# A change to a kernel

A Trainium2 kernel in raw Bass. Each change is traced through the code before it is run; then its result is given, and at the end why.

## The inputs

The reference program's inputs, by name, type and shape:

~~~text
x: float32 [1, 2048, 256]
ctx_1024: float32 [1, 1601, 256]
g_xattn: float32 [1]
g_ffn: float32 [1]
L0_xattn_Wq: float32 [256, 32]
L0_xattn_bq: float32 [32]
L0_xattn_Wk: float32 [256, 32]
L0_xattn_bk: float32 [32]
L0_xattn_Wv: float32 [256, 32]
L0_xattn_bv: float32 [32]
L0_xattn_Wo: float32 [32, 256]
L0_xattn_bo: float32 [256]
L0_ffn_router_w: float32 [256, 8]
L0_ffn_router_b: float32 [8]
L0_ffn_w1: float32 [8, 256, 1024]
L0_ffn_b1: float32 [8, 1024]
L0_ffn_w2: float32 [8, 1024, 256]
L0_ffn_b2: float32 [8, 256]
~~~

## The kernel

This version passes the check below. Parts that the changes do not touch are left out, as marked.

~~~python
from contextlib import ExitStack
import numpy as np
import concourse.bass as bass
from concourse import mybir
F32 = mybir.dt.float32
F32R = mybir.dt.float32r
BF16 = mybir.dt.bfloat16
F16 = mybir.dt.float16
I32 = mybir.dt.int32
U32 = mybir.dt.uint32
ALU = mybir.AluOpType
ACT = mybir.ActivationFunctionType
AX = mybir.AxisListType
P = 128
S = 2048
D = 256
KEYS = 1601
NH = 8
HD = 4
E = 8
TOPK = 512
FF = 1024
EPS = 1e-5
SCALE = 1.0 / np.sqrt(np.float32(D / NH))
QT = S // P
NC = 4
CT = QT // NC
CW = CT * P
NKT = -(-KEYS // P)
FULLKT = KEYS // P
KREST = KEYS - FULLKT * P
HG = 4
NG = NH // HG
KB = [(0, 512), (512, 512), (1024, 512), (1536, KREST)]
NKB = len(KB) * NG
MAXW = 401
MAXSTEP = 400
HALVES = CT * HG * 2
KROW_M = 24
BITS = 30
BIG = 4096.0
KD = D // P
NF = FF // P
NT = TOPK // P
C_ID, C_SEL, C_LOW, C_GRP = 0, 128, 256, 384
C_MASK = 512
C_HEAD = 517
C_PT = 521
C_ONE = C_PT + 2 * QT
C_ALL = C_ONE + 128
C_IOTA = C_ALL
C_END = C_IOTA + TOPK
def constants():
    c = np.zeros((P, C_END), np.float32)
    r = np.arange(P)
    c[:, C_ID:C_ID + P] = np.eye(P)
    c[:, C_SEL:C_SEL + P] = (r[:, None] == 32 * (r[None, :] // 32) + HD)
    c[:, C_LOW:C_LOW + P] = r[:, None] < r[None, :]
    c[:, C_GRP:C_GRP + P] = (r[:, None] // QT) == (r[None, :] // QT)
    part = (r % 32) // HD
    q_part = np.array([0, 0, 1, 1, 0, 2, 0, 0])[part]
    k_part = np.array([0, 1, 0, 1, 2, 0, 0, 0])[part]
    c[:, C_MASK + 0] = -1.0 * (q_part >= 1)
    c[:, C_MASK + 1] = -1.0 * (q_part >= 2)
    c[:, C_MASK + 2] = -1.0 * (k_part >= 1)
    c[:, C_MASK + 3] = -1.0 * (k_part >= 2)
    c[:, C_MASK + 4] = (r % 32 == KROW_M) | (r % 32 == KROW_M + 1)
    for hh in range(HG):
        c[:, C_HEAD + hh] = r // 32 == hh
    c[:, C_PT:C_PT + 2 * QT:2] = r[:, None]
    c[:, C_PT + 1:C_PT + 2 * QT:2] = np.arange(QT)[None, :]
    c[:, C_ONE:C_ONE + P] = 1.0
    c[:, C_IOTA:] = np.arange(TOPK)[None, :]
    bits = np.broadcast_to((1 << np.arange(BITS - 1, -1, -1)).astype(np.int32), (P, BITS))
    return c, np.ascontiguousarray(bits)
def build(nc, x, ctxt, g_x, g_f, Wq, bq, Wk, bk, Wv, bv, Wo, bo, rw, rb, w1, b1, w2, b2, cf, cbits, out, x2d):
    x_v = x.rearrange("o (p t) d -> (o p) t d", t=QT)
    out_v = out.rearrange("o (p t) d -> (o p) t d", t=QT)
    out_rows = out.rearrange("o s d -> (o s) d")
# ... lines 80 to 84 left out
    with es:
        def sb(name, shape, dt=F32):
            return es.enter_context(nc.sbuf_tensor(name, shape, dt))
        def sem(name):
            return es.enter_context(nc.semaphore(name))
        cst = sb("cst", [P, C_END])
        bits = sb("bits", [P, BITS], I32)
        ident = cst[:, C_ID:C_ID + P]
        ident_bf = sb("ident_bf", [P, P], BF16)
        low_bf = sb("low_bf", [P, P], BF16)
        grp_bf = sb("grp_bf", [P, P], BF16)
# ... lines 96 to 103 left out
        w2raw = sb("w2raw", [P, NF, D])
        w1h = sb("w1h", [P, KD, FF], F32R)
        w1l = sb("w1l", [P, KD, FF], F32R)
        w2h = sb("w2h", [P, NF, D], F32R)
        w2l = sb("w2l", [P, NF, D], F32R)
        arena = ExitStack()
        def ar(name, shape, dt=F32):
            return arena.enter_context(nc.sbuf_tensor(name, shape, dt))
# ... lines 112 to 149 left out
        with nc.sbuf_tensor("ctx_sb", [P, NKT, D], F32) as ctx_sb, nc.sbuf_tensor("ctxT", [P, KD, KEYS], F32) as ctxT:
# ... lines 151 to 156 left out
        toks = sb("toks", [P, NT, D])
# ... lines 158 to 160 left out
        h1h = sb("h1h", [P, NF, TOPK], F32R)
# ... lines 162 to 167 left out
        rsum = sb("rsum", [P, QT])
        score = sb("score", [P, E, QT])
        scoreT = sb("scoreT", [P, P])
        ge = sb("ge", [P, P])
        cand = sb("cand", [P, 1], I32)
        thr = sb("thr", [P, 1], I32)
        met = sb("met", [P, 1])
        cnt = sb("cnt", [P, 1], BF16)
        dthr = sb("dthr", [P, P])
        gteq = sb("gteq", [P, 2, E * QT], BF16)
        onesw = sb("onesw", [P, 2 * E * QT])
# ... lines 179 to 188 left out
        gall = sb("gall", [P, E, NT])
        idx_new = sb("idx_new", [P, NT], U32)
        idx_get = sb("idx_get", [P, NT], U32)
        idx_put = sb("idx_put", [P, NT], U32)
        ps = es.enter_context(nc.psum_tensor("ps", [P, 8, 512], F32))
        PV, JOB = 6, 7
        job = ps[:, JOB, :]
        s_cst, s_wts, s_gate, s_rwts, s_b1, s_b2 = [sem(n) for n in ("consts_in", "weights_in", "gates_in", "router_in", "b1_in", "b2_in")]
# ... lines 197 to 214 left out
        s_dve = sem("vector_chain")
        s_rd, s_re, s_sct, s_cnt, s_tot, s_dthr, s_thrb, s_gteq, s_rank, s_pos = [sem(n) for n in (
            "router_shifted", "router_exp", "score_transposed", "tile_counts", "expert_counts", "threshold_diag",
            "threshold_spread", "above_and_equal", "ranks", "positions")]
        s_score = sem("router_scores")
        s_oh, s_sl, s_slt, s_idx, s_idxt = [sem(n) for n in ("onehots", "slots", "slots_taken", "indices", "indices_taken")]
        s_ip, s_ig = sem("put_indices"), sem("get_indices")
        s_gat, s_tr, s_th, s_tl = sem("rows_gathered"), sem("rows_transposed"), sem("rows_high"), sem("rows_low")
        s_w1in, s_w2in, s_w1h, s_w1l, s_w2h, s_w2l = [sem(n) for n in ("w1_in", "w2_in", "w1_high", "w1_low", "w2_high", "w2_low")]
        s_W1, s_hf, s_hh, s_hl = sem("up_done"), sem("h_ready"), sem("h_high"), sem("h_low")
        s_W2, s_bi, s_eo, s_put = sem("down_done"), sem("b2_added"), sem("expert_out"), sem("rows_added")
        block = es.enter_context(nc.Block())
        def kt_rows(kt):
            return P if kt < FULLKT else KREST
        def at_least(eng, s, n):
            if isinstance(n, int) and n <= 0:
                return
            eng.wait_ge(s, n)
        def apart(eng, s, n):
            at_least(eng, s, n)
            if not isinstance(n, int):
                eng.nop(nofuse=True)
        MS = NKT - 2
        def halves_of(kt):
            return range(HALVES * min(kt, MS) // MS, HALVES * min(kt + 1, MS) // MS)
        @block.sync
        def _(sp):
            sp.sem_inc(s_x2st, 16)
            sp.dma_start(cst[:, :], cf).then_inc(s_cst, 16)
            for j in range(3):
                sp.dma_start(ctx_sb[:, 4 * j:4 * j + 4, :], ctx_v[:, 4 * j:4 * j + 4, :]).then_inc(s_ctx[j], 16)
            sp.dma_start(ctx_sb[0:KREST, FULLKT, :], ctxt[0, FULLKT * P:KEYS, :]).then_inc(s_ctx[3], 16)
            for t, w in ((wk_sb, Wk), (wq_sb, Wq), (wv_sb, Wv)):
                sp.dma_start(t[:, :, :], w.rearrange("(k p) n -> p k n", p=P)).then_inc(s_wts, 16)
            for j, b in enumerate((bq, bk, bv)):
                sp.dma_start(bias_sb[0:1, 32 * j:32 * j + 32], b.rearrange("(o n) -> o n", o=1)).then_inc(s_wts, 16)
            for c in range(NC):
                sp.dma_start(xs[:, CT * c:CT * c + CT, :], x_v[:, CT * c:CT * c + CT, :]).then_inc(s_x[c], 16)
            for j, g in enumerate((g_x, g_f)):
                sp.dma_start(gates[:, j:j + 1], g.partition_broadcast(P)).then_inc(s_gate, 16)
            sp.dma_start(bob[:, :], bo.partition_broadcast(P)).then_inc(s_gate, 16)
            sp.wait_ge(s_zero, 1)
            for h in range(NH):
                hh = h % HG
                sp.dma_start(wo_r[32 * hh:32 * hh + HD, h // HG, :], Wo[HD * h:HD * h + HD, :]).then_inc(s_rwts, 16)
            sp.dma_start(rw_sb[:, :, :], rw.rearrange("(k p) e -> p k e", p=P)).then_inc(s_rwts, 16)
            sp.dma_start(rb_sb[:, :], rb.rearrange("(e o) -> e o", o=1)).then_inc(s_rwts, 16)
            sp.dma_start(bits[:, :], cbits).then_inc(s_rwts, 16)
            sp.dma_start(b1_sb[:, :], b1.rearrange("e (f p) -> (e f) p", p=P)).then_inc(s_b1, 16)
            sp.dma_start(b2b[:, :, :], b2.rearrange("e h -> (e h)").partition_broadcast(P)).then_inc(s_b2, 16)
            sp.dma_start(w1raw[:, :, :], w1_v[:, 0, :, :]).then_inc(s_w1in, 16)
            sp.dma_start(w2raw[:, :, :], w2_v[:, 0, :, :]).then_inc(s_w2in, 16)
            with sp.Fori(0, NC) as c:
                sp.wait_ge(s_x1, 2 * c + 2)
                sp.dma_start(out_v[:, bass.ts(c, CT), :], xs[:, bass.ts(c, CT), :]).then_inc(s_out1, 16)
                sp.wait_ge(s_x2, c + 1)
                sp.dma_start(x2_v[:, bass.ts(c, CT), :], x2[:, :, :]).then_inc(s_x2st, 16)
            with sp.Fori(1, E) as e:
                sp.wait_ge(s_w1h, e)
                sp.wait_ge(s_w1l, e)
                sp.dma_start(w1raw[:, :, :], w1_v[:, bass.ds(e, 1), :, :]).then_inc(s_w1in, 16)
                sp.wait_ge(s_w2h, e)
                sp.wait_ge(s_w2l, e)
                sp.dma_start(w2raw[:, :, :], w2_v[:, bass.ds(e, 1), :, :]).then_inc(s_w2in, 16)
            sp.wait_ge(s_out1, 16 * NC)
            sp.wait_ge(s_x2st, 16 * (NC + 1))
            sp.wait_ge(s_put, 16 * NT * E)
        @block.gpsimd
        def _(pool):
# ... lines 284 to 286 left out
            nc.gpsimd.memset(wkr[:, :, :, :], 0.0)
            nc.gpsimd.memset(bqkr[:, :, :], 0.0).then_inc(s_zero, 1)
            nc.gpsimd.memset(mparts[:, :, :, :], 0.0).then_inc(s_zero, 1)
            nc.gpsimd.memset(vp[:, :, :, :, :], 0.0).then_inc(s_zero, 1)
            def rstd(c, mv, rs, s_mv, s_ve, s_rs):
                apart(pool, s_mv, c + 1)
                nc.gpsimd.tensor_scalar(rs[:, :], mv[:, :, 1], EPS, None, ALU.add).then_inc(s_ve, 1)
                apart(pool, s_ve, c + 1)
                nc.gpsimd.tensor_tensor(rs[:, :], rs[:, :], mhalfp[:, :], ALU.pow).then_inc(s_rs, 1)
            def add_bo(c):
                apart(pool, s_xn, c + 1)
                nc.gpsimd.tensor_tensor(xs[:, bass.ts(c, CT), :], xs[:, bass.ts(c, CT), :],
                                        bob[:, :].unsqueeze(1).to_broadcast([P, CT, D]), ALU.add).then_inc(s_xb, 1)
            rstd(0, mv1, rstd1, s_mv1, s_ve1, s_rs1)
            pool.wait_ge(s_bob, 1)
            add_bo(0)
            def chunk(i, last, first):
                if not last:
                    rstd(i + 1, mv1, rstd1, s_mv1, s_ve1, s_rs1)
                    add_bo(i + 1)
                if not first:
                    rstd(i - 1, mv2, rstd2, s_mv2, s_ve2, s_rs2)
# ... lines 309 to 312 left out
            rstd(NC - 1, mv2, rstd2, s_mv2, s_ve2, s_rs2)
            def w1_low(e):
                pool.wait_ge(s_w1h, e + 1)
                nc.gpsimd.tensor_tensor(w1l[:, :, :], w1raw[:, :, :], w1h[:, :, :].bitcast(F32), ALU.subtract).then_inc(s_w1l, 1)
            def w2_low(e):
                pool.wait_ge(s_w2h, e + 1)
                nc.gpsimd.tensor_tensor(w2l[:, :, :], w2raw[:, :, :], w2h[:, :, :].bitcast(F32), ALU.subtract).then_inc(s_w2l, 1)
            def gather(e):
                pool.wait_ge(s_idx, e + 1)
                nc.gpsimd.tensor_copy(idx_get[:, :], idx_new[:, :]).then_inc(s_ig, 1)
                pool.wait_ge(s_ig, e + 1)
                for t in range(NT):
                    nc.gpsimd.indirect_dma_start(
                        out=toks[:, t, :], out_offset=None, in_=x2d,
                        in_offset=bass.IndirectOffsetOnAxis(ap=idx_get[:, t:t + 1], axis=0)).then_inc(s_gat, 16)
            def scatter(e):
                for t in range(NT):
                    apart(pool, s_eo, NT * e + t + 1)
                    nc.gpsimd.indirect_dma_start(
                        out=out_rows, out_offset=bass.IndirectOffsetOnAxis(ap=idx_put[:, t:t + 1], axis=0),
                        in_=eo[:, t, :], in_offset=None, compute_op=ALU.add).then_inc(s_put, 16)
            w1_low(0)
            pool.wait_ge(s_x2st, 16 * (NC + 1))
            gather(0)
            w2_low(0)
            pool.wait_ge(s_out1, 16 * NC)
            def expert(e):
                pool.wait_ge(s_idx, e + 2)
                at_least(pool, s_put, 16 * NT * e)
                apart(pool, s_gat, 16 * NT * (e + 1))
                nc.gpsimd.tensor_copy(idx_put[:, :], idx_get[:, :]).then_inc(s_ip, 1)
                apart(pool, s_ip, e + 1)
                nc.gpsimd.tensor_copy(idx_get[:, :], idx_new[:, :]).then_inc(s_ig, 1)
                pool.wait_ge(s_ig, e + 2)
                apart(pool, s_tr, KD * (e + 1))
                for t in range(NT):
                    nc.gpsimd.indirect_dma_start(
                        out=toks[:, t, :], out_offset=None, in_=x2d,
                        in_offset=bass.IndirectOffsetOnAxis(ap=idx_get[:, t:t + 1], axis=0)).then_inc(s_gat, 16)
                w1_low(e + 1)
                scatter(e)
                w2_low(e + 1)
            expert(0)
            with pool.Fori(1, E - 1) as e:
                expert(e)
            pool.wait_ge(s_put, 16 * NT * (E - 1))
            nc.gpsimd.tensor_copy(idx_put[:, :], idx_get[:, :]).then_inc(s_ip, 1)
            pool.wait_ge(s_ip, E)
            scatter(E - 1)
        @block.scalar
        def _(act):
            act.wait_ge(s_gate, 48)
            nc.scalar.activation(tg[:, :], gates[:, :], ACT.Tanh).then_inc(s_tg, 1)
            def take(dst, src, s):
                return nc.scalar.activation(dst, src, ACT.Copy).then_inc(s, 1)
            def qk_bias(n, g, w, col, bank, s_ready, cnt_ready):
                act.wait_ge(s_ready, cnt_ready)
                at_least(act, s_rows, n - 1)
                nc.scalar.activation(xf[:, g, 0:w], ps[:, bank, 0:w], ACT.Identity,
                                     bias=biasqk[:, col:col + 1]).then_inc(s_xf, 1)
            for j in range(4):
                for k in range(KD):
# ... lines 375 to 383 left out
            def take_T(c):
                for k in range(KD):
                    act.wait_ge(s_T, KD * c + k + 1)
                    take(xnT[:, k, :], job, s_Tt)
# ... lines 388 to 390 left out
            def exps(c, g, kt, i0):
                w = kt_rows(kt)
                step = NKT * (2 * c + g) + kt
                par = (NKT * g + kt) % 2
                for hh in range(HG):
                    act.wait_ge(s_sc, HG * step + hh + 1)
                    if hh == 0:
                        at_least(act, s_pv, step - 1)
                    nc.scalar.activation(probs[0:w, par, hh, :], ps[0:w, hh % 2, :], ACT.Exp,
                                         scale=float(SCALE)).then_inc(s_ex, 1)
            def take_o(u, g):
                act.wait_ge(s_pv, NKT * (u + 1))
                take(osb[:, g, :], ps[:, PV, :], s_o)
            def take_X(c):
                for k in range(KD):
                    act.wait_ge(s_X, KD * c + k + 1)
                    take(x2T[:, k, :], job, s_Xt)
            def take_R(c):
                act.wait_ge(s_R, c + 1)
                nc.scalar.activation(lgT[:, :], ps[0:E, JOB, :], ACT.Identity, bias=rb_sb[:, :]).then_inc(s_lgT, 1)
# ... lines 411 to 436 left out
            take_o(2 * NC - 1, 1)
            def w1_high(e):
                act.wait_ge(s_w1in, 16 * (e + 1))
                take(w1h[:, :, :], w1raw[:, :, :], s_w1h)
            def w2_high(e):
                act.wait_ge(s_w2in, 16 * (e + 1))
                take(w2h[:, :, :], w2raw[:, :, :], s_w2h)
            take_X(NC - 1)
            take_R(NC - 1)
            act.wait_ge(s_rd, 1)
            nc.scalar.activation(rex[:, :, :], rex[:, :, :], ACT.Exp).then_inc(s_re, 1)
            w1_high(0)
            w2_high(0)
            def rows_high(e):
                for k in range(KD):
                    act.wait_ge(s_tr, KD * e + k + 1)
                    take(tokh[:, k, :], ps[:, 1 + k, :], s_th)
            rows_high(0)
            def expert(e, more):
                for f in range(NF):
                    n = NF * e + f
                    bank = 3 + f % 2
                    act.wait_ge(s_W1, n + 1)
                    at_least(act, s_hl, n - 1)
                    bias = b1T[:, bass.ds(n, 1)]
                    nc.scalar.activation(hf[:, f % 2, :], ps[:, bank, :], ACT.Relu, bias=bias).then_inc(s_hf, 1)
                    nc.scalar.activation(h1h[:, f, :], ps[:, bank, :], ACT.Relu, bias=bias).then_inc(s_hh, 1)
                    if f == 1:
                        if not (isinstance(e, int) and e == 0):
                            w2_high(e)
                if more:
                    rows_high(e + 1)
                    w1_high(e + 1)
                for t in range(NT):
                    n = NT * e + t
                    act.wait_ge(s_bi, n + 1)
                    if t == 0:
                        at_least(act, s_put, 16 * NT * e)
                    nc.scalar.activation(eo[:, t, :], biased[:, t % 2, :], ACT.Copy,
                                         scale=gall[:, bass.ds(e, 1), t]).then_inc(s_eo, 1)
            expert(0, True)
            with act.Fori(1, E - 1) as e:
# ... lines 479 to 481 left out
        def _(dve):
            chain = [0]
            def link(ins):
                chain[0] += 1
                ins.then_inc(s_dve, 1)
                dve.wait_ge(s_dve, chain[0])
            dve.wait_ge(s_cst, 16)
            nc.vector.tensor_copy(ident_bf[:, :], ident)
# ... lines 490 to 511 left out
            def ln_stats(c, src, st, mv, s_st, s_mv):
                for t in range(CT):
                    last = nc.vector.bn_stats(st[:, t, :], src(t))
                last.then_inc(s_st, 1)
                apart(dve, s_st, c + 1)
                for t in range(CT):
                    last = nc.vector.bn_aggr(mv[:, t, :], st[:, t, :])
                last.then_inc(s_mv, 1)
            def ln_apply(c, src, dst, mv, rs, s_rs, s_done):
                dve.wait_ge(s_rs, c + 1)
                for t in range(CT):
                    last = nc.vector.tensor_scalar(dst[:, t, :], src(t), mv[:, t, 0:1], rs[:, t:t + 1], ALU.subtract, ALU.mult)
                last.then_inc(s_done, 1)
            def xs_tile(c):
                return lambda t: xs[:, bass.ds(CT * c + t, 1), :]
            def ln1_stats(c):
                ln_stats(c, xs_tile(c), stats1, mv1, s_st1, s_mv1)
            def ln1_apply(c):
                at_least(dve, s_T, KD * c)
                ln_apply(c, xs_tile(c), xn, mv1, rstd1, s_rs1, s_xn)
            def ln2_stats(c):
                apart(dve, s_x1, 2 * c + 2)
                ln_stats(c, xs_tile(c), stats2, mv2, s_st2, s_mv2)
            def ln2_apply(c):
                dve.wait_ge(s_x2st, 16 * (c + 1))
                ln_apply(c, xs_tile(c), x2, mv2, rstd2, s_rs2, s_x2)
            def split(n, half, w, mask, dst):
                dve.wait_ge(s_xf, n + 1)
                src = xf[:, half, 0:w]
                nc.vector.tensor_copy(c1[:, 0:w], src).then_inc(s_c1, 1)
                dve.wait_ge(s_c1, n + 1)
                nc.vector.scalar_tensor_tensor(t1[:, 0:w], c1[:, 0:w], cst[:, C_MASK + mask:C_MASK + mask + 1], src,
                                               ALU.mult, ALU.add).then_inc(s_t1, 1)
                dve.wait_ge(s_t1, n + 1)
                nc.vector.tensor_copy(c2[:, 0:w], t1[:, 0:w]).then_inc(s_c2, 1)
                dve.wait_ge(s_c2, n + 1)
                nc.vector.scalar_tensor_tensor(dst, c2[:, 0:w], cst[:, C_MASK + mask + 1:C_MASK + mask + 2], t1[:, 0:w],
                                               ALU.mult, ALU.add).then_inc(s_rows, 1)
# ... lines 550 to 566 left out
            def max_half(u, j):
                dve.wait_ge(s_mm, HALVES * u + j + 1)
                b = 2 + 2 * (j % 2)
                nc.vector.tensor_reduce(mhalf[:, j:j + 1], ps[:, b:b + 2, 0:MAXW], AX.XY, ALU.max).then_inc(s_mr, 1)
            def max_parts(u):
                dve.wait_ge(s_mr, HALVES * (u + 1))
                nc.vector.tensor_reduce(nmax[:, :], mhalf[:, :].rearrange("p (n h) -> p n h", h=2), AX.X, ALU.max,
                                        negate=True).then_inc(s_nm, 1)
                dve.wait_ge(s_nm, u + 1)
                at_least(dve, s_mpl, u)
                nm = nmax[:, :].rearrange("p (t h) -> p t h", h=HG)
                nc.vector.tensor_copy(mparts[:, :, :, KROW_M], nm).then_inc(s_mhi, 1)
                dve.wait_ge(s_mhi, u + 1)
                nc.vector.tensor_tensor(mparts[:, :, :, KROW_M + 1], nm, mparts[:, :, :, KROW_M], ALU.subtract).then_inc(s_mp, 1)
            def q_full(u, c, g):
                dve.wait_ge(s_mpl, u + 1)
                at_least(dve, s_sc, HG * NKT * (u - 1))
                nc.vector.tensor_tensor(qfull[:, g, :], job, qrows[:, g, bass.ts(c, CW)], ALU.add).then_inc(s_qf, 1)
            def normalise(u, c, g):
                dve.wait_ge(s_S, u + 1)
                nc.vector.reciprocal(rec[:, :], job).then_inc(s_rec, 1)
                dve.wait_ge(s_rec, u + 1)
                nc.vector.tensor_tensor(onT[:, g, :], osb[:, g, :], rec[:, :], ALU.mult).then_inc(s_on, 1)
            def residual(c, j):
                dve.wait_ge(s_W, 2 * c + j + 1)
                dve.wait_ge(s_xb, c + 1)
                rows = xs[:, bass.ds(CT * c + 2 * j, 2), :]
                nc.vector.scalar_tensor_tensor(rows, job.rearrange("p (t d) -> p t d", t=2), tg[:, 0:1], rows,
                                               ALU.mult, ALU.add).then_inc(s_x1, 1)
            def take_L(c):
                dve.wait_ge(s_L, c + 1)
                nc.vector.tensor_copy(lg[:, bass.ts(c, CT), :], job[:, 0:CT * E].rearrange("p (t e) -> p t e", e=E)).then_inc(s_lg, 1)
# ... lines 599 to 653 left out
            dve.wait_ge(s_b1p, 1)
            nc.vector.tensor_copy(b1T[:, :], ps[:, 2, 0:E * NF]).then_inc(s_b1t, 1)
            take_L(c)
            dve.wait_ge(s_lg, NC)
# ... lines 658 to 660 left out
            nc.vector.tensor_tensor(rex[:, :, :], lg[:, :, :], rmax[:, :].unsqueeze(2).to_broadcast([P, QT, E]),
                                    ALU.subtract).then_inc(s_rd, 1)
            nc.vector.memset(thr[:, :], 0)
            nc.vector.memset(onesw[:, :], 1.0)
            nc.vector.tensor_copy(dat[:, :, :, 0:2], cst[:, C_PT:C_PT + 2 * QT].rearrange("p (t j) -> p t j", j=2)
                                  .unsqueeze(1).to_broadcast([P, E, QT, 2]))
            dve.wait_ge(s_re, 1)
            link(nc.vector.tensor_reduce(rsum[:, :], rex[:, :, :], AX.X, ALU.add))
            link(nc.vector.reciprocal(rsum[:, :], rsum[:, :]))
            nc.vector.tensor_tensor(score[:, :, :], rex[:, :, :].rearrange("p t e -> p e t"),
                                    rsum[:, :].unsqueeze(1).to_broadcast([P, E, QT]), ALU.mult).then_inc(s_score, 1)
            dve.wait_ge(s_sct, 1)
            link(nc.vector.tensor_copy(scoreT[:, :], ps[:, 0, 0:P]))
            base = chain[0]
            with dve.Fori(0, BITS) as b:
                nc.vector.tensor_tensor(cand[:, :], thr[:, :], bits[:, bass.ds(b, 1)], ALU.bitwise_or).then_inc(s_dve, 1)
                dve.wait_ge(s_dve, base + 3 * b + 1)
                nc.vector.tensor_scalar(ge[:, :], scoreT[:, :], cand[:, :].bitcast(F32), None, ALU.is_ge, ALU.add,
                                        accum_out=cnt[:, :]).then_inc(s_cnt, 1)
                dve.wait_ge(s_tot, b + 1)
                nc.vector.scalar_tensor_tensor(met[:, :], ps[:, 1, 0:1], float(TOPK), cand[:, :].bitcast(F32),
                                               ALU.is_ge, ALU.mult).then_inc(s_dve, 1)
                dve.wait_ge(s_dve, base + 3 * b + 2)
                nc.vector.tensor_tensor(thr[:, :].bitcast(F32), thr[:, :].bitcast(F32), met[:, :], ALU.max).then_inc(s_dve, 1)
                dve.wait_ge(s_dve, base + 3 * b + 3)
            chain[0] = base + 3 * BITS
            nc.vector.tensor_scalar(dthr[:, :], ident, thr[:, :].bitcast(F32), None, ALU.mult).then_inc(s_dthr, 1)
            dve.wait_ge(s_thrb, 1)
            sc_flat = score[:, :, :].rearrange("p e t -> p (e t)")
# ... lines 690 to 712 left out
            def onehots(e, ts):
                for t in ts:
                    if t == 0:
                        at_least(dve, s_sl, e)
                    ins = nc.vector.tensor_scalar(onehot[:, t, :], iota_h[:, :], pos[:, bass.ds(QT * e + t, 1)], None, ALU.is_equal)
                    if t == QT - 1:
                        ins.then_inc(s_oh, 1)
            s_slot = s_dve
            ch = chain[0]
            def slots(e):
                dve.wait_ge(s_sl, e + 1)
                nc.vector.tensor_copy(slot[:, :, :], ps[:, 0, 0:5 * NT].rearrange("p (t j) -> p t j", j=5)).then_inc(s_slt, 1)
                dve.wait_ge(s_slt, e + 1)
                at_least(dve, s_ig, e)
                nc.vector.scalar_tensor_tensor(idx_new[:, :], slot[:, :, 0], float(QT), slot[:, :, 1], ALU.mult, ALU.add).then_inc(s_idx, 1)
                nc.vector.tensor_tensor(gsum[:, :], slot[:, :, 2], slot[:, :, 3], ALU.add).then_inc(s_dve, 1)
                dve.wait_ge(s_dve, ch + 2 * e + 1)
                nc.vector.tensor_tensor(gsum[:, :], gsum[:, :], slot[:, :, 4], ALU.add).then_inc(s_dve, 1)
                dve.wait_ge(s_dve, ch + 2 * e + 2)
                nc.vector.tensor_scalar(gall[:, bass.ds(e, 1), :], gsum[:, :].unsqueeze(1), tg[:, 1:2], None, ALU.mult)
            def rows_low(e):
                for k in range(KD):
                    dve.wait_ge(s_th, KD * e + k + 1)
                    nc.vector.tensor_tensor(tokl[:, k, :], ps[:, 1 + k, :], tokh[:, k, :].bitcast(F32), ALU.subtract).then_inc(s_tl, 1)
# ... lines 737 to 742 left out
            def expert(e, more, more2):
                for f in range(NF):
                    n = NF * e + f
                    dve.wait_ge(s_hh, n + 1)
                    nc.vector.tensor_tensor(h1l[:, f, :], hf[:, f % 2, :], h1h[:, f, :].bitcast(F32), ALU.subtract).then_inc(s_hl, 1)
                    if more2:
                        onehots(e + 2, (2 * f, 2 * f + 1))
                if more:
                    rows_low(e + 1)
                if more2:
                    slots(e + 2)
                for t in range(NT):
                    n = NT * e + t
                    dve.wait_ge(s_W2, n + 1)
                    at_least(dve, s_eo, n - 1)
                    nc.vector.tensor_tensor(biased[:, t % 2, :].unsqueeze(1), ps[:, 5 + t % 2, 0:D].unsqueeze(1),
                                            b2b[:, bass.ds(e, 1), :], ALU.add).then_inc(s_bi, 1)
            expert(0, True, True)
            with dve.Fori(1, E - 2) as e:
# ... lines 762 to 765 left out
        def _(pe):
# ... lines 767 to 771 left out
            def k_project(j, g):
                lo, w = KB[j]
                n = NG * j + g
                pe.wait_ge(s_ctt, KD * (j + 1))
                at_least(pe, s_xf, n - 1)
                for k in range(KD):
                    last = mm(ps[:, 4 + g, 0:w], wkr[:, k, g, :], ctxT[:, k, lo:lo + w], start=(k == 0), stop=(k == KD - 1))
                last.then_inc(s_kp, 1)
            def transpose_xn(c, k):
                pe.wait_ge(s_xn, c + 1)
                for t in range(CT):
                    last = nc.tensor.transpose(job[:, P * t:P * t + P], xn[:, t, P * k:P * k + P], ident)
                last.then_inc(s_T, 1)
            def q_project(c, g):
                pe.wait_ge(s_Tt, KD * (c + 1))
                for k in range(KD):
                    last = mm(job, wqr[:, k, g, :], xnT[:, k, :], start=(k == 0), stop=(k == KD - 1))
                last.then_inc(s_Q, 1)
# ... lines 790 to 818 left out
            def max_scores(u, c, g, j):
                t, hh, half = j // (2 * HG), (j // 2) % HG, j % 2
                if j == 0:
                    pe.wait_ge(s_rows, NKB + u + 1)
                at_least(pe, s_mr, HALVES * u + j - 1)
                q = qrows[:, g, bass.ds(CW * c + P * t, P)]
                for b in range(2):
                    lo = MAXSTEP * (2 * half + b)
                    last = mm(ps[:, 2 + 2 * (j % 2) + b, 0:MAXW], q, kpad[:, HG * g + hh, lo:lo + MAXW], start=True, stop=True)
                last.then_inc(s_mm, 1)
            def place_max(u):
                pe.wait_ge(s_mp, u + 1)
                for t in range(CT):
                    last = mm(job[:, P * t:P * t + P], mparts[:, t, :, :].rearrange("p h r -> p (h r)"), ident_bf[:, :], start=True, stop=True)
                last.then_inc(s_mpl, 1)
            def pv(step, c, g, kt):
                w = kt_rows(kt)
                par = (NKT * g + kt) % 2
                pe.wait_ge(s_ex, HG * (step + 1))
                if kt == 0:
                    at_least(pe, s_o, 2 * c + g)
                for hh in range(HG):
                    last = mm(ps[32 * hh:32 * hh + 32, PV, :], vp[0:w, kt, g, hh, :], probs[0:w, par, hh, :],
                              start=(kt == 0), stop=(kt == NKT - 1))
                last.then_inc(s_pv, 1)
            def spread_sums(u, g):
                pe.wait_ge(s_o, u + 1)
                mm(job, cst[:, C_SEL:C_SEL + P], osb[:, g, :], start=True, stop=True).then_inc(s_S, 1)
            def wo(c, j):
                if j == 0:
                    pe.wait_ge(s_on, 2 * c + 2)
                for t in range(2):
                    for g in range(NG):
                        a = P * (2 * j + t)
                        last = mm(job[:, D * t:D * t + D], onT[:, g, a:a + P], wo_r[:, g, :], start=(g == 0), stop=(g == NG - 1))
                last.then_inc(s_W, 1)
            def transpose_x2(c, k):
                pe.wait_ge(s_x2, c + 1)
                for t in range(CT):
                    last = nc.tensor.transpose(job[:, P * t:P * t + P], x2[:, t, P * k:P * k + P], ident)
                last.then_inc(s_X, 1)
            def router(c):
                pe.wait_ge(s_Xt, KD * (c + 1))
                for k in range(KD):
                    last = mm(job[0:E, :], rw_sb[:, k, :], x2T[:, k, :], start=(k == 0), stop=(k == KD - 1))
                last.then_inc(s_R, 1)
            def transpose_logits(c):
                apart(pe, s_lgT, c + 1)
                for t in range(CT):
                    last = nc.tensor.transpose(job[:, E * t:E * t + E], lgT[:, P * t:P * t + P], cst[0:E, C_ID:C_ID + E])
                last.then_inc(s_L, 1)
# ... lines 870 to 879 left out
                def short(fn, reader, *a):
                    at_least(pe, *owner[0])
                    fn(*a)
                    owner[0] = reader
# ... lines 884 to 935 left out
            pe.wait_ge(s_b1, 16)
            nc.tensor.transpose(ps[:, 2, 0:E * NF], b1_sb[:, :], cst[0:E * NF, C_ID:C_ID + E * NF]).then_inc(s_b1p, 1)
            pe.wait_ge(s_x1, 2 * c + 2)
            transpose_x2(c, 0)
# ... lines 940 to 942 left out
            transpose_logits(c)
            pe.wait_ge(s_score, 1)
            nc.tensor.transpose(ps[:, 0, 0:P], score[:, :, :].rearrange("p e t -> p (e t)"), ident).then_inc(s_sct, 1)
            with pe.Fori(0, BITS) as b:
                pe.wait_ge(s_cnt, b + 1)
                mm(ps[:, 1, 0:1], grp_bf[:, :], cnt[:, :], start=True, stop=True).then_inc(s_tot, 1)
            pe.wait_ge(s_dthr, 1)
            mm(ps[:, 2, 0:P], cst[:, C_ONE:C_ONE + P], dthr[:, :], start=True, stop=True).then_inc(s_thrb, 1)
            pe.wait_ge(s_gteq, 1)
            mm(ps[:, 3, 0:256], low_bf[:, :], gteq[:, :, :].rearrange("p j n -> p (j n)"), start=True, stop=True)
            mm(ps[:, 4, 0:P], ones_bf[:, :], gteq[:, 0, :], start=True, stop=True).then_inc(s_rank, 1)
            pe.wait_ge(s_pos, 1)
            def fill_slots(e):
                pe.wait_ge(s_oh, e + 1)
                at_least(pe, s_slt, e)
                for s in range(NT):
                    for t in range(QT):
                        last = mm(ps[:, 0, 5 * s:5 * s + 5], onehot[:, t, P * s:P * s + P],
                                  dat[:, bass.ds(e, 1), t, :], start=(t == 0), stop=(t == QT - 1))
                last.then_inc(s_sl, 1)
            def transpose_rows(e):
                pe.wait_ge(s_gat, 16 * NT * (e + 1))
                at_least(pe, s_tl, KD * e)
                for k in range(KD):
                    for t in range(NT):
                        last = nc.tensor.transpose(ps[:, 1 + k, P * t:P * t + P], toks[:, t, P * k:P * k + P], ident)
                    last.then_inc(s_tr, 1)
            fill_slots(0)
            fill_slots(1)
            transpose_rows(0)
            def expert(e, more, more2):
                pe.wait_ge(s_w1h, e + 1)
                pe.wait_ge(s_w1l, e + 1)
                pe.wait_ge(s_th, KD * (e + 1))
                pe.wait_ge(s_tl, KD * (e + 1))
                for f in range(NF):
                    at_least(pe, s_hh, NF * e + f - 1)
                    terms = [(w, r, k) for k in range(KD) for w, r in ((w1h, tokh), (w1h, tokl), (w1l, tokh))]
                    for n, (w, r, k) in enumerate(terms):
                        last = mm(ps[:, 3 + f % 2, :], w[:, k, P * f:P * f + P], r[:, k, :], start=(n == 0), stop=(n == len(terms) - 1))
                    last.then_inc(s_W1, 1)
                if more:
                    transpose_rows(e + 1)
                if more2:
                    fill_slots(e + 2)
                pe.wait_ge(s_w2h, e + 1)
                pe.wait_ge(s_w2l, e + 1)
                for t in range(NT):
                    at_least(pe, s_bi, NT * e + t - 1)
                    for f in range(NF):
                        if t == 0:
                            pe.wait_ge(s_hl, NF * e + f + 1)
                        for n, (h, w) in enumerate(((h1h, w2h), (h1h, w2l), (h1l, w2h))):
                            last = mm(ps[:, 5 + t % 2, 0:D], h[:, f, P * t:P * t + P], w[:, f, :],
                                      start=(f == 0 and n == 0), stop=(f == NF - 1 and n == 2))
                    last.then_inc(s_W2, 1)
# ... lines 999 to 1003 left out
INS = ["x", "ctx_1024", "g_xattn", "g_ffn", "L0_xattn_Wq", "L0_xattn_bq", "L0_xattn_Wk", "L0_xattn_bk", "L0_xattn_Wv",
       "L0_xattn_bv", "L0_xattn_Wo", "L0_xattn_bo", "L0_ffn_router_w", "L0_ffn_router_b", "L0_ffn_w1", "L0_ffn_b1",
       "L0_ffn_w2", "L0_ffn_b2"]
def kernel(**inputs):
    import concourse.bacc as bacc
    from concourse.bass_utils import run_bass_kernel_spmd
    nc = bacc.Bacc("TRN2", target_bir_lowering=False, num_devices=1)
    arrays = {f"in_{n}": np.ascontiguousarray(inputs[n]) for n in INS}
    arrays["in_consts"], arrays["in_bits"] = constants()
    args = [nc.dram_tensor(n, a.shape, mybir.dt.from_np(a.dtype), kind="ExternalInput").ap() for n, a in arrays.items()]
    out = nc.dram_tensor("out", (1, S, D), F32, kind="ExternalOutput").ap()
    x2d = nc.dram_tensor("x2_rows", (S, D), F32, kind="Internal").ap()
    build(nc, *args, out, x2d)
    r = run_bass_kernel_spmd(nc, [arrays], core_ids=[0])
    return r.results[0]["out"]
~~~

## The check

Each version is built for the chip and then run in the instruction-level simulator with its race detector on. The run must end, and the outputs must be finite and agree with the reference within bounds. A version can fail by a data race, a semaphore race, a deadlock, NaN or inf, wrong values, a read of memory that it has not written, or a refusal by the build. The simulator fills memory that was never written with NaN and refuses most reads of bytes that still belong to an earlier tile.

## Change 1, to the kernel above

~~~diff
--- before.py
+++ after.py
@@ -38,9 +38,14 @@
 HALVES = CT * HG * 2
 KROW_M = 24
 BITS = 30
+DIGIT = 3
+WAYS = 1 << DIGIT
+STEPS = BITS // DIGIT
+TURNS = 2
 BIG = 4096.0
 KD = D // P
 NF = FF // P
+UP_BANKS = (3, 4)
 NT = TOPK // P
 C_ID, C_SEL, C_LOW, C_GRP = 0, 128, 256, 384
 C_MASK = 512
@@ -71,9 +76,9 @@
     c[:, C_PT + 1:C_PT + 2 * QT:2] = np.arange(QT)[None, :]
     c[:, C_ONE:C_ONE + P] = 1.0
     c[:, C_IOTA:] = np.arange(TOPK)[None, :]
-    bits = np.broadcast_to((1 << np.arange(BITS - 1, -1, -1)).astype(np.int32), (P, BITS))
-    return c, np.ascontiguousarray(bits)
-def build(nc, x, ctxt, g_x, g_f, Wq, bq, Wk, bk, Wv, bv, Wo, bo, rw, rb, w1, b1, w2, b2, cf, cbits, out, x2d):
+    digits = np.arange(WAYS)[None, :] << (DIGIT * np.arange(STEPS - 1, -1, -1))[:, None]
+    return c, np.ascontiguousarray(np.broadcast_to(digits.astype(np.int32), (P, STEPS, WAYS)))
+def build(nc, x, ctxt, g_x, g_f, Wq, bq, Wk, bk, Wv, bv, Wo, bo, rw, rb, w1, b1, w2, b2, cf, cdigits, out, x2d):
     x_v = x.rearrange("o (p t) d -> (o p) t d", t=QT)
     out_v = out.rearrange("o (p t) d -> (o p) t d", t=QT)
     out_rows = out.rearrange("o s d -> (o s) d")
@@ -88,7 +93,7 @@
         def sem(name):
             return es.enter_context(nc.semaphore(name))
         cst = sb("cst", [P, C_END])
-        bits = sb("bits", [P, BITS], I32)
+        digits = sb("digits", [P, STEPS, WAYS], I32)
         ident = cst[:, C_ID:C_ID + P]
         ident_bf = sb("ident_bf", [P, P], BF16)
         low_bf = sb("low_bf", [P, P], BF16)
@@ -169,10 +174,10 @@
         score = sb("score", [P, E, QT])
         scoreT = sb("scoreT", [P, P])
         ge = sb("ge", [P, P])
-        cand = sb("cand", [P, 1], I32)
+        cand = sb("cand", [P, WAYS], I32)
         thr = sb("thr", [P, 1], I32)
-        met = sb("met", [P, 1])
-        cnt = sb("cnt", [P, 1], BF16)
+        met = sb("met", [P, WAYS])
+        cnt = sb("cnt", [P, WAYS], BF16)
         dthr = sb("dthr", [P, P])
         gteq = sb("gteq", [P, 2, E * QT], BF16)
         onesw = sb("onesw", [P, 2 * E * QT])
@@ -189,6 +194,7 @@
         gall = sb("gall", [P, E, NT])
         idx_new = sb("idx_new", [P, NT], U32)
         idx_get = sb("idx_get", [P, NT], U32)
+        idx_mid = sb("idx_mid", [P, NT], U32)
         idx_put = sb("idx_put", [P, NT], U32)
         ps = es.enter_context(nc.psum_tensor("ps", [P, 8, 512], F32))
         PV, JOB = 6, 7
@@ -218,7 +224,7 @@
             "threshold_spread", "above_and_equal", "ranks", "positions")]
         s_score = sem("router_scores")
         s_oh, s_sl, s_slt, s_idx, s_idxt = [sem(n) for n in ("onehots", "slots", "slots_taken", "indices", "indices_taken")]
-        s_ip, s_ig = sem("put_indices"), sem("get_indices")
+        s_ip, s_im, s_ig = sem("put_indices"), sem("middle_indices"), sem("get_indices")
         s_gat, s_tr, s_th, s_tl = sem("rows_gathered"), sem("rows_transposed"), sem("rows_high"), sem("rows_low")
         s_w1in, s_w2in, s_w1h, s_w1l, s_w2h, s_w2l = [sem(n) for n in ("w1_in", "w2_in", "w1_high", "w1_low", "w2_high", "w2_low")]
         s_W1, s_hf, s_hh, s_hl = sem("up_done"), sem("h_ready"), sem("h_high"), sem("h_low")
@@ -259,7 +265,7 @@
                 sp.dma_start(wo_r[32 * hh:32 * hh + HD, h // HG, :], Wo[HD * h:HD * h + HD, :]).then_inc(s_rwts, 16)
             sp.dma_start(rw_sb[:, :, :], rw.rearrange("(k p) e -> p k e", p=P)).then_inc(s_rwts, 16)
             sp.dma_start(rb_sb[:, :], rb.rearrange("(e o) -> e o", o=1)).then_inc(s_rwts, 16)
-            sp.dma_start(bits[:, :], cbits).then_inc(s_rwts, 16)
+            sp.dma_start(digits[:, :, :], cdigits).then_inc(s_rwts, 16)
             sp.dma_start(b1_sb[:, :], b1.rearrange("e (f p) -> (e f) p", p=P)).then_inc(s_b1, 16)
             sp.dma_start(b2b[:, :, :], b2.rearrange("e h -> (e h)").partition_broadcast(P)).then_inc(s_b2, 16)
             sp.dma_start(w1raw[:, :, :], w1_v[:, 0, :, :]).then_inc(s_w1in, 16)
@@ -273,7 +279,7 @@
                 sp.wait_ge(s_w1h, e)
                 sp.wait_ge(s_w1l, e)
                 sp.dma_start(w1raw[:, :, :], w1_v[:, bass.ds(e, 1), :, :]).then_inc(s_w1in, 16)
-                sp.wait_ge(s_w2h, e)
+                sp.wait_ge(s_w2h, 4 * e)
                 sp.wait_ge(s_w2l, e)
                 sp.dma_start(w2raw[:, :, :], w2_v[:, bass.ds(e, 1), :, :]).then_inc(s_w2in, 16)
             sp.wait_ge(s_out1, 16 * NC)
@@ -315,16 +321,26 @@
                 pool.wait_ge(s_w1h, e + 1)
                 nc.gpsimd.tensor_tensor(w1l[:, :, :], w1raw[:, :, :], w1h[:, :, :].bitcast(F32), ALU.subtract).then_inc(s_w1l, 1)
             def w2_low(e):
-                pool.wait_ge(s_w2h, e + 1)
+                apart(pool, s_w2h, 4 * (e + 1))
                 nc.gpsimd.tensor_tensor(w2l[:, :, :], w2raw[:, :, :], w2h[:, :, :].bitcast(F32), ALU.subtract).then_inc(s_w2l, 1)
             def gather(e):
-                pool.wait_ge(s_idx, e + 1)
+                apart(pool, s_idx, e + 1)
                 nc.gpsimd.tensor_copy(idx_get[:, :], idx_new[:, :]).then_inc(s_ig, 1)
-                pool.wait_ge(s_ig, e + 1)
+                apart(pool, s_tr, KD * e)
+                apart(pool, s_ig, e + 1)
                 for t in range(NT):
                     nc.gpsimd.indirect_dma_start(
                         out=toks[:, t, :], out_offset=None, in_=x2d,
                         in_offset=bass.IndirectOffsetOnAxis(ap=idx_get[:, t:t + 1], axis=0)).then_inc(s_gat, 16)
+            def keep_put(e):
+                at_least(pool, s_put, 16 * NT * e)
+                apart(pool, s_im, e + 1)
+                nc.gpsimd.tensor_copy(idx_put[:, :], idx_mid[:, :]).then_inc(s_ip, 1)
+                apart(pool, s_ip, e + 1)
+            def keep_mid(e):
+                apart(pool, s_gat, 16 * NT * (e + 1))
+                nc.gpsimd.tensor_copy(idx_mid[:, :], idx_get[:, :]).then_inc(s_im, 1)
+                apart(pool, s_im, e + 1)
             def scatter(e):
                 for t in range(NT):
                     apart(pool, s_eo, NT * e + t + 1)
@@ -332,33 +348,28 @@
                         out=out_rows, out_offset=bass.IndirectOffsetOnAxis(ap=idx_put[:, t:t + 1], axis=0),
                         in_=eo[:, t, :], in_offset=None, compute_op=ALU.add).then_inc(s_put, 16)
             w1_low(0)
+            w2_low(0)
             pool.wait_ge(s_x2st, 16 * (NC + 1))
             gather(0)
-            w2_low(0)
+            keep_mid(0)
+            gather(1)
             pool.wait_ge(s_out1, 16 * NC)
-            def expert(e):
-                pool.wait_ge(s_idx, e + 2)
-                at_least(pool, s_put, 16 * NT * e)
-                apart(pool, s_gat, 16 * NT * (e + 1))
-                nc.gpsimd.tensor_copy(idx_put[:, :], idx_get[:, :]).then_inc(s_ip, 1)
-                apart(pool, s_ip, e + 1)
-                nc.gpsimd.tensor_copy(idx_get[:, :], idx_new[:, :]).then_inc(s_ig, 1)
-                pool.wait_ge(s_ig, e + 2)
-                apart(pool, s_tr, KD * (e + 1))
-                for t in range(NT):
-                    nc.gpsimd.indirect_dma_start(
-                        out=toks[:, t, :], out_offset=None, in_=x2d,
-                        in_offset=bass.IndirectOffsetOnAxis(ap=idx_get[:, t:t + 1], axis=0)).then_inc(s_gat, 16)
-                w1_low(e + 1)
+            def expert(e, more, more2):
+                if more:
+                    w1_low(e + 1)
+                keep_put(e)
+                if more:
+                    keep_mid(e + 1)
+                if more2:
+                    gather(e + 2)
                 scatter(e)
-                w2_low(e + 1)
-            expert(0)
-            with pool.Fori(1, E - 1) as e:
-                expert(e)
-            pool.wait_ge(s_put, 16 * NT * (E - 1))
-            nc.gpsimd.tensor_copy(idx_put[:, :], idx_get[:, :]).then_inc(s_ip, 1)
-            pool.wait_ge(s_ip, E)
-            scatter(E - 1)
+                if more:
+                    w2_low(e + 1)
+            expert(0, True, True)
+            with pool.Fori(1, E - 2) as e:
+                expert(e, True, True)
+            expert(E - 2, True, False)
+            expert(E - 1, False, False)
         @block.scalar
         def _(act):
             act.wait_ge(s_gate, 48)
@@ -438,15 +449,17 @@
             def w1_high(e):
                 act.wait_ge(s_w1in, 16 * (e + 1))
                 take(w1h[:, :, :], w1raw[:, :, :], s_w1h)
-            def w2_high(e):
+            def w2_high(e, piece):
                 act.wait_ge(s_w2in, 16 * (e + 1))
-                take(w2h[:, :, :], w2raw[:, :, :], s_w2h)
+                a = 2 * piece
+                take(w2h[:, a:a + 2, :], w2raw[:, a:a + 2, :], s_w2h)
             take_X(NC - 1)
             take_R(NC - 1)
             act.wait_ge(s_rd, 1)
             nc.scalar.activation(rex[:, :, :], rex[:, :, :], ACT.Exp).then_inc(s_re, 1)
             w1_high(0)
-            w2_high(0)
+            for piece in range(4):
+                w2_high(0, piece)
             def rows_high(e):
                 for k in range(KD):
                     act.wait_ge(s_tr, KD * e + k + 1)
@@ -455,18 +468,17 @@
             def expert(e, more):
                 for f in range(NF):
                     n = NF * e + f
-                    bank = 3 + f % 2
+                    bank = UP_BANKS[f % 2]
                     act.wait_ge(s_W1, n + 1)
                     at_least(act, s_hl, n - 1)
                     bias = b1T[:, bass.ds(n, 1)]
+                    nc.scalar.activation(h1h[:, f, :], ps[:, bank, :], ACT.Relu, bias=bias).then_inc(s_hh, 1)
                     nc.scalar.activation(hf[:, f % 2, :], ps[:, bank, :], ACT.Relu, bias=bias).then_inc(s_hf, 1)
-                    nc.scalar.activation(h1h[:, f, :], ps[:, bank, :], ACT.Relu, bias=bias).then_inc(s_hh, 1)
-                    if f == 1:
-                        if not (isinstance(e, int) and e == 0):
-                            w2_high(e)
+                    if 1 <= f <= 4 and not (isinstance(e, int) and e == 0):
+                        w2_high(e, f - 1)
                 if more:
+                    w1_high(e + 1)
                     rows_high(e + 1)
-                    w1_high(e + 1)
                 for t in range(NT):
                     n = NT * e + t
                     act.wait_ge(s_bi, n + 1)
@@ -661,6 +673,7 @@
             nc.vector.tensor_tensor(rex[:, :, :], lg[:, :, :], rmax[:, :].unsqueeze(2).to_broadcast([P, QT, E]),
                                     ALU.subtract).then_inc(s_rd, 1)
             nc.vector.memset(thr[:, :], 0)
+            nc.vector.memset(cnt[:, 0:1], float(P))
             nc.vector.memset(onesw[:, :], 1.0)
             nc.vector.tensor_copy(dat[:, :, :, 0:2], cst[:, C_PT:C_PT + 2 * QT].rearrange("p (t j) -> p t j", j=2)
                                   .unsqueeze(1).to_broadcast([P, E, QT, 2]))
@@ -672,18 +685,24 @@
             dve.wait_ge(s_sct, 1)
             link(nc.vector.tensor_copy(scoreT[:, :], ps[:, 0, 0:P]))
             base = chain[0]
-            with dve.Fori(0, BITS) as b:
-                nc.vector.tensor_tensor(cand[:, :], thr[:, :], bits[:, bass.ds(b, 1)], ALU.bitwise_or).then_inc(s_dve, 1)
+            def search_step(b):
+                nc.vector.tensor_tensor(cand[:, :].unsqueeze(1), thr[:, :].unsqueeze(1).to_broadcast([P, 1, WAYS]),
+                                        digits[:, bass.ds(b, 1), :], ALU.bitwise_or).then_inc(s_dve, 1)
                 dve.wait_ge(s_dve, base + 3 * b + 1)
-                nc.vector.tensor_scalar(ge[:, :], scoreT[:, :], cand[:, :].bitcast(F32), None, ALU.is_ge, ALU.add,
-                                        accum_out=cnt[:, :]).then_inc(s_cnt, 1)
+                for v in range(1, WAYS):
+                    last = nc.vector.tensor_scalar(ge[:, :], scoreT[:, :], cand[:, v:v + 1].bitcast(F32), None, ALU.is_ge, ALU.add,
+                                                   accum_out=cnt[:, v:v + 1])
+                last.then_inc(s_cnt, 1)
                 dve.wait_ge(s_tot, b + 1)
-                nc.vector.scalar_tensor_tensor(met[:, :], ps[:, 1, 0:1], float(TOPK), cand[:, :].bitcast(F32),
+                nc.vector.scalar_tensor_tensor(met[:, :], ps[:, 1, 0:WAYS], float(TOPK), cand[:, :].bitcast(F32),
                                                ALU.is_ge, ALU.mult).then_inc(s_dve, 1)
                 dve.wait_ge(s_dve, base + 3 * b + 2)
-                nc.vector.tensor_tensor(thr[:, :].bitcast(F32), thr[:, :].bitcast(F32), met[:, :], ALU.max).then_inc(s_dve, 1)
+                nc.vector.tensor_reduce(thr[:, :].bitcast(F32), met[:, :], AX.X, ALU.max).then_inc(s_dve, 1)
                 dve.wait_ge(s_dve, base + 3 * b + 3)
-            chain[0] = base + 3 * BITS
+            with dve.Fori(0, TURNS) as turn:
+                for j in range(STEPS // TURNS):
+                    search_step(STEPS // TURNS * turn + j)
+            chain[0] = base + 3 * STEPS
             nc.vector.tensor_scalar(dthr[:, :], ident, thr[:, :].bitcast(F32), None, ALU.mult).then_inc(s_dthr, 1)
             dve.wait_ge(s_thrb, 1)
             sc_flat = score[:, :, :].rearrange("p e t -> p (e t)")
@@ -743,14 +762,14 @@
             def expert(e, more, more2):
                 for f in range(NF):
                     n = NF * e + f
-                    dve.wait_ge(s_hh, n + 1)
+                    dve.wait_ge(s_hf, n + 1)
                     nc.vector.tensor_tensor(h1l[:, f, :], hf[:, f % 2, :], h1h[:, f, :].bitcast(F32), ALU.subtract).then_inc(s_hl, 1)
                     if more2:
-                        onehots(e + 2, (2 * f, 2 * f + 1))
+                        onehots(e + 2, range(3 * f, min(3 * f + 3, QT)))
+                if more2:
+                    slots(e + 2)
                 if more:
                     rows_low(e + 1)
-                if more2:
-                    slots(e + 2)
                 for t in range(NT):
                     n = NT * e + t
                     dve.wait_ge(s_W2, n + 1)
@@ -943,9 +962,10 @@
             transpose_logits(c)
             pe.wait_ge(s_score, 1)
             nc.tensor.transpose(ps[:, 0, 0:P], score[:, :, :].rearrange("p e t -> p (e t)"), ident).then_inc(s_sct, 1)
-            with pe.Fori(0, BITS) as b:
-                pe.wait_ge(s_cnt, b + 1)
-                mm(ps[:, 1, 0:1], grp_bf[:, :], cnt[:, :], start=True, stop=True).then_inc(s_tot, 1)
+            with pe.Fori(0, TURNS) as turn:
+                for j in range(STEPS // TURNS):
+                    pe.wait_ge(s_cnt, STEPS // TURNS * turn + j + 1)
+                    mm(ps[:, 1, 0:WAYS], grp_bf[:, :], cnt[:, :], start=True, stop=True).then_inc(s_tot, 1)
             pe.wait_ge(s_dthr, 1)
             mm(ps[:, 2, 0:P], cst[:, C_ONE:C_ONE + P], dthr[:, :], start=True, stop=True).then_inc(s_thrb, 1)
             pe.wait_ge(s_gteq, 1)
@@ -976,16 +996,16 @@
                 pe.wait_ge(s_th, KD * (e + 1))
                 pe.wait_ge(s_tl, KD * (e + 1))
                 for f in range(NF):
-                    at_least(pe, s_hh, NF * e + f - 1)
+                    at_least(pe, s_hf, NF * e + f - 1)
                     terms = [(w, r, k) for k in range(KD) for w, r in ((w1h, tokh), (w1h, tokl), (w1l, tokh))]
                     for n, (w, r, k) in enumerate(terms):
-                        last = mm(ps[:, 3 + f % 2, :], w[:, k, P * f:P * f + P], r[:, k, :], start=(n == 0), stop=(n == len(terms) - 1))
+                        last = mm(ps[:, UP_BANKS[f % 2], :], w[:, k, P * f:P * f + P], r[:, k, :], start=(n == 0), stop=(n == len(terms) - 1))
                     last.then_inc(s_W1, 1)
                 if more:
                     transpose_rows(e + 1)
                 if more2:
                     fill_slots(e + 2)
-                pe.wait_ge(s_w2h, e + 1)
+                pe.wait_ge(s_w2h, 4 * (e + 1))
                 pe.wait_ge(s_w2l, e + 1)
                 for t in range(NT):
                     at_least(pe, s_bi, NT * e + t - 1)
@@ -1009,7 +1029,7 @@
     from concourse.bass_utils import run_bass_kernel_spmd
     nc = bacc.Bacc("TRN2", target_bir_lowering=False, num_devices=1)
     arrays = {f"in_{n}": np.ascontiguousarray(inputs[n]) for n in INS}
-    arrays["in_consts"], arrays["in_bits"] = constants()
+    arrays["in_consts"], arrays["in_digits"] = constants()
     args = [nc.dram_tensor(n, a.shape, mybir.dt.from_np(a.dtype), kind="ExternalInput").ap() for n, a in arrays.items()]
     out = nc.dram_tensor("out", (1, S, D), F32, kind="ExternalOutput").ap()
     x2d = nc.dram_tensor("x2_rows", (S, D), F32, kind="Internal").ap()
~~~

### Trace

1. The hunks in diff order.
 - Constants `DIGIT=3, WAYS=8, STEPS=10, TURNS=2, UP_BANKS=(3,4)`; the `bits` table becomes `digits` [P,10,8].
 - SBUF: `digits`, `cand`, `met` and `cnt` widen to 8 columns, and `idx_mid` is new. Semaphore `s_im` is new.
 - SP: the `digits` load, and a wait of `s_w2h >= 4*e`.
 - Pool: `gather`, `keep_put`, `keep_mid` and a new expert order.
 - ACT: `w2_high` in four pieces, `h1h` before `hf`, `w1_high` before `rows_high`.
 - DVE: memset of `cnt[:,0:1]`, an eight-way search, a wait on `s_hf`, one-hots in threes, `slots` before `rows_low`.
 - PE: search loop of 2x5 trips, waits on `s_hf`, `UP_BANKS`, `s_w2h >= 4*(e+1)`.

2. Digit table. `arange(8)[None] << (3*arange(9..0))[:,None]` is [10,8], broadcast to [128,10,8]. The largest value is 7<<27, which fits int32. All digits together reach 0x3FFFFFFF, the same 30 bits as before. The DMA shape matches, and `s_rwts` still gets one increment of 16 for it. The wait that covers the load is in a chunk left out, but its total is unchanged.

3. Search operands. `cand.unsqueeze(1)` is [P,1,8], `thr` is broadcast from [P,1,1] to [P,1,8], and `digits[:, ds(b,1), :]` is [P,1,8]. The compare takes `cand[:, v:v+1].bitcast(F32)`, a [P,1] fp32 pointer scalar. `met` reads `ps[:,1,0:8]` (one PSUM tensor input) and `cand` [P,8]. The reduce over X gives [P,1]. All are legal for VectorE.

4. Does anybody write `cnt[:,0]`? The loop writes columns 1..7 only. `nc.vector.memset(cnt[:, 0:1], float(P))` writes column 0 before the loop, and the later `link` waits on the same FIFO engine stand between it and the first `s_cnt`. The group sum is 16*128 = 2048 >= 512, so column 0 always qualifies and yields `thr` itself. That keeps the old threshold when no higher digit qualifies. Counts up to 128 are exact in BF16. Positive floats order like their bit patterns, so the maximum is the largest qualifying candidate. The result equals that of the 30-step binary search.

5. Search counts. Each step adds 3 to `s_dve` (cand, met, thr). Step b=0 waits base+1, +2, +3; b=5 (turn 1, j 0) waits base+16..18; b=9 waits base+28..30. `chain[0] = base + 3*STEPS` = base+30, which agrees. `s_cnt` and `s_tot` reach 10. PE at turn 1, j 4 waits for 10. The rewrite of `cnt` at b+1 follows `s_tot >= b+1`, and the PE write of bank 1 at b+1 follows `s_cnt >= b+2`, which comes after DVE finished reading bank 1.

6. Do the seven compares race over `ge`? They write the same 128 columns back to back with no wait, and nobody reads `ge`. The Trainium skill warns about read-after-write on VectorE; here only writes overlap, in a strict FIFO with one pipeline that the next op does not enter before it drains. The `cnt` columns are disjoint, and the increment rides on the last of them, as `ln_stats` does with `bn_stats`. Some doubt about the detector remains for `ge`, but no line shows an unordered reader.

7. Index rotation on Pool. `gather(0)`: `s_ig`=1, DMAs bring `s_gat` to 64. `keep_mid(0)` waits 64 and copies get to mid, `s_im`=1, waited. `gather(1)` waits `s_idx>=2`, overwrites `idx_get` (its DMAs are complete), then waits `s_tr>=2` before writing `toks`. In `expert(0)`, `keep_put(0)` waits `s_im>=1` and copies mid to put; `keep_mid(1)` waits `s_gat>=128`; `gather(2)` waits `s_idx>=3` and `s_tr>=4`. `scatter(0)` uses put. Middle, e=3: `s_put>=192`, `s_im>=4`, `s_gat>=320`, `gather(5)` with `s_tr>=10`. Last: `expert(6)` makes `keep_mid(7)` and no gather; `expert(7)` waits `s_put>=448` and `s_im>=8`, then scatters. Each expert scatters its own indices.

8. Could two gathers share `s_gat` in flight? `keep_mid(e+1)` waits 64*(e+2) before `gather(e+2)` is issued, so the count never mixes. `scatter(e)` likewise follows `s_put >= 64*e`, so accumulating DMAs of two experts never meet in `out`.

9. Does Pool deadlock by gathering ahead of `scatter(e)`? `gather(e+2)` needs `slots(e+2)` from DVE expert e, which needs `fill_slots(e+2)`, which follows `transpose_rows(e+1)` on PE. That needs `s_gat >= 64*(e+2)`, from `gather(e+1)` in the previous Pool trip. `slots(e+2)` also needs `s_ig >= e+2`, from that same gather. No link leads to `scatter(e)`, so the chain runs. With `slots` ahead of `rows_low(e+1)`, PE needs only `s_tl >= KD*(e+1)`, given by `rows_low(e)` earlier.

10. One-hots: f=0 does 0..2, f=4 does 12..14, f=5 does 15 and increments `s_oh`, and f=6,7 are empty ranges. All 16 are made before `slots`.

11. w1 path. `w1_high(e+1)` runs after ACT saw `s_W1 >= 8e+8`, so PE has finished with `w1h`. SP loaded after `s_w1h` and `s_w1l` reached e+1. Pool's `w1_low(e+1)` now heads the trip and waits `s_w1h >= e+2`; ACT reaches that without anything of this Pool trip, since `w1_low(e)` and `gather(e+1)` are behind it.

12. w2 path. Pieces cover rows 0-1, 2-3, 4-5, 6-7 of NF=8. The counts are 4 after expert 0 and 8 after f=4 of expert 1. SP at e=1 waits 4 and `s_w2l>=1`; PE waits 4(e+1); Pool waits 4(e+2) at the tail of trip e. ACT's first piece at f=1 follows `s_W1 >= 8e+2`. MATMULs complete in program order, so the previous down projection has left `w2h`. Is Pool stuck at the tail of trip e until ACT reaches f=4 of expert e+1? That needs up projections with `w1l` e+1 and rows e+1, both supplied earlier, so it clears.

13. `h1h` and `hf`. DVE waits `s_hf >= n+1`; ACT is strict FIFO, so `h1h`, issued first, is complete as well. PE's `s_hf >= 8e+f-1` covers both reads of the bank from two turns ago. ACT's `s_hl >= n-1` protects `hf[f%2]`. Nothing printed still relies on `s_hh`.

14. `w2_low(0)` now precedes the `s_x2st` wait. It needs `w2_high(0,3)`, directly after `w1_high(0)`, which `w1_low(0)` already awaited. SBUF growth is about 200 bytes for `digits` and under 100 for the rest. The total cannot be formed. The prologue order of `slots(0)`, `slots(1)` and `rows_low(0)` on DVE is left out.

15. Weighing. No certain fault was found. The riskiest new access is the write to `toks` by the early `gather(e+2)`, closed by `apart(pool, s_tr, KD * e)` inside `gather`. The unguarded rewrites of `ge` are the leftover doubt. The forecast is a pass.

Verdict before the run: it passes the check (chance of passing: 84 in 100).

### Result

The version failed with a data race.

~~~text
RaceCondition: Single-core race (core 0)
WRITE(ge) without proper synchronization with prior op WRITE(ge) which is DVE instruction #544, but this WRITE is only synchronized with DVE instructions through #543.
Prior Instruction I-2904 : DVE TensorScalarPtr wait:S[vector_chain]>=R[DVE_tmp_2901] out=[dt.float32@ge_set:[[128, 128], [1, 128]], dt.bfloat16@cnt_set+1:[[8, 128], [1, 1]]] in=[dt.float32@scoreT_set:[[128, 128], [1, 128]], dt.float32@cand_set+1:[[8, 128], [1, 1]]] op0=AluOpType.is_ge reverse0=False op1=AluOpType.add reverse1=False apply_transpose=False is_tensor_scalar_addr=False is_scalar_tensor_tensor=False is_tensor_tensor_scan=False negate_second_output=False 
Current Instruction I-2905 : DVE TensorScalarPtr out=[dt.float32@ge_set:[[128, 128], [1, 128]], dt.bfloat16@cnt_set+2:[[8, 128], [1, 1]]] in=[dt.float32@scoreT_set:[[128, 128], [1, 128]], dt.float32@cand_set+2:[[8, 128], [1, 1]]] op0=AluOpType.is_ge reverse0=False op1=AluOpType.add reverse1=False apply_transpose=False is_tensor_scalar_addr=False is_scalar_tensor_tensor=False is_tensor_tensor_scan=False negate_second_output=False 
~~~

## Trying a fix

The message pairs two eight-way compares on DVE. Prior instruction I-2904 (#544) writes `ge` and column 1 of `cnt`; current instruction I-2905 writes the same `ge` and column 2, synchronized only through #543. The new `for v in range(1, WAYS)` issues seven compares, all with output `ge[:, :]`. Only the last has an increment, on `s_cnt`, and no wait separates them. The old loop made one compare per step, ordered by `s_tot`. Step 6 named these rewrites but took queue order as sufficient. A repair needs an ordering wait between each pair of neighbouring compares. A separate `ge` slice per compare would also do, but takes SBUF whose total cannot be recounted. The waits add six increments of `s_dve`, so a step makes 9, or `WAYS + 1`, and `chain[0]` must follow.

~~~diff
--- before.py
+++ after.py
@@ -689,19 +689,22 @@
                 nc.vector.tensor_tensor(cand[:, :].unsqueeze(1), thr[:, :].unsqueeze(1).to_broadcast([P, 1, WAYS]),
                                         digits[:, bass.ds(b, 1), :], ALU.bitwise_or).then_inc(s_dve, 1)
-                dve.wait_ge(s_dve, base + 3 * b + 1)
+                dve.wait_ge(s_dve, base + (WAYS + 1) * b + 1)
                 for v in range(1, WAYS):
                     last = nc.vector.tensor_scalar(ge[:, :], scoreT[:, :], cand[:, v:v + 1].bitcast(F32), None, ALU.is_ge, ALU.add,
                                                    accum_out=cnt[:, v:v + 1])
+                    if v < WAYS - 1:
+                        last.then_inc(s_dve, 1)
+                        dve.wait_ge(s_dve, base + (WAYS + 1) * b + 1 + v)
                 last.then_inc(s_cnt, 1)
                 dve.wait_ge(s_tot, b + 1)
                 nc.vector.scalar_tensor_tensor(met[:, :], ps[:, 1, 0:WAYS], float(TOPK), cand[:, :].bitcast(F32),
                                                ALU.is_ge, ALU.mult).then_inc(s_dve, 1)
-                dve.wait_ge(s_dve, base + 3 * b + 2)
+                dve.wait_ge(s_dve, base + (WAYS + 1) * b + WAYS)
                 nc.vector.tensor_reduce(thr[:, :].bitcast(F32), met[:, :], AX.X, ALU.max).then_inc(s_dve, 1)
-                dve.wait_ge(s_dve, base + 3 * b + 3)
+                dve.wait_ge(s_dve, base + (WAYS + 1) * b + WAYS + 1)
             with dve.Fori(0, TURNS) as turn:
                 for j in range(STEPS // TURNS):
                     search_step(STEPS // TURNS * turn + j)
-            chain[0] = base + 3 * STEPS
+            chain[0] = base + (WAYS + 1) * STEPS
             nc.vector.tensor_scalar(dthr[:, :], ident, thr[:, :].bitcast(F32), None, ALU.mult).then_inc(s_dthr, 1)
             dve.wait_ge(s_thrb, 1)
~~~

Compares 1 to 6 now each increment `s_dve` and are awaited at offsets 2 to 7 of their step; `met` gives 8 and `thr` 9, so ten steps end at base + 90. Compare 7 is ordered before the next step through `s_cnt` and `s_tot`. No space is added. The risks are a left-out line that rests on the old count, the extra register expressions, and a second fault hidden behind this early stop. The printed index and weight handshakes recount correctly, so passing is likely. Chance of passing: 84 in 100.

The patched version passed the check.

The run confirms that the overlapping `ge` writes were the fault and that the recount to 9 per step holds; the patched version was not run on a chip. The patch cures the fault by ordering each pair of neighbouring compares. It gives up any overlap between them, which one `ge` slice per compare would have allowed at the price of SBUF. The eight-way search itself stays.

## Why change 1 failed

The rule comes from the message: a second VectorE write to the same bytes needs synchronization with the first, even though both are on one engine. Before the change, one compare per trip met it, because `dve.wait_ge(s_tot, b + 1)` and the `s_dve` waits stood before the next write of `ge`.

On a chip, the disputed bytes matter to nobody: no printed line reads `ge`, and the `cnt` columns that are read do not overlap. VectorE runs as a strict FIFO, but the Trainium skill says that an instruction that is not held starts before the earlier one has drained, so the writes may overlap in time. The objection is therefore the checker's only.

The trace in hindsight. Step 6 went wrong. It asked the right question about `ge[:, :]` and then closed it with "nobody reads `ge`" and a pipeline "that the next op does not enter before it drains". The Trainium skill calls that drain no data-visibility fence and adds that an op that is not held starts earlier. The step treated dead bytes on one queue as exempt, though it kept some doubt about the detector. Its comparison with `ln_stats` is true of the `cnt` columns and of the increment on the last of them, but it does not cover `ge`: `bn_stats(st[:, t, :], ...)` writes a different slice on each trip.

The `s_dve`, `s_c1` and `s_st` waits in the printed code separate dependent VectorE ops, so they gave no precedent for leaving two writes of the same bytes without a wait. Step 15 repeated the point as a "leftover doubt" and ranked it below the `toks` write. Steps 5 and 7 hold when recounted, including 30 for `s_dve` and 10 for `s_cnt` before the patch, and 320 for `s_gat` at e=3.

To carry over. When one VectorE instruction is unrolled into several with no wait between them, check every output of each, the unread elementwise output beside `accum_out` included, for bytes shared with an earlier one that has not been waited for, because this race detector rejects unsynchronized write-after-write on VectorE.
